# A change to a kernel

A Trainium2 kernel in raw Bass. Each change is traced through the code before it is run; then its result is given, and at the end why.

## The inputs

From the reference program:

~~~python
kernel_name = 'mk_recurrent_d1_jaxref_r8_8d5eb6'
~~~

The reference program's inputs, by name, type and shape:

~~~text
L0_attn_hidden_states: float32 [2, 1024, 512]
L0_attn_W_in: float32 [2048, 512]
L0_attn_conv_w: float32 [1024, 4]
L0_attn_conv_b: float32 [1024]
L0_attn_W_x: float32 [64, 1024]
L0_attn_W_dt: float32 [1024, 32]
L0_attn_b_dt: float32 [1024]
L0_attn_A_log: float32 [1024, 16]
L0_attn_D: float32 [1024]
L0_attn_W_out: float32 [512, 1024]
L0_ffn_gate_w: float32 [512, 8]
L0_ffn_expert_w: float32 [8, 512, 512]
~~~

## The kernel

This version passes the check below. Parts that the changes do not touch are left out, as marked.

~~~python
from contextlib import ExitStack
import concourse.bass as bass
from concourse import mybir
F32 = mybir.dt.float32
I32 = mybir.dt.int32
ALU = mybir.AluOpType
ACT = mybir.ActivationFunctionType
AX_X = mybir.AxisListType.X
P = 128
BATCH, SEQ, H = 2, 1024, 512
D_IN, N, K, R, E = 1024, 16, 4, 32, 8
TOK = BATCH * SEQ
TC = 512
NCH = TOK // TC
PER_ROW = SEQ // TC
NT = D_IN // P
HK = H // P
TT = TC // P
NG = 4
NQ = N // NG
CH = P // NG
NR = P // CH
# ... lines 23 to 27 left out
DECAYS, DRIVES = 4, 2
REP = 16 * NG
PAIRS = NT // 2
SLOTS = 2 * TC // P + E - 1
ROWS = SLOTS * P
START = 1
def is_zero(i):
    return isinstance(i, int) and i == 0
def scan_moe(nc, x, win, wdt0, wx, wring, gate_w, means, a_log, conv_w, conv_b, d_skip,
             w_x7, token_ids, route_consts, bc_dram, xn_rows, order, slot_rows, out):
    with ExitStack() as ctx:
# ... lines 39 to 42 left out
        def sem(name):
            return ctx.enter_context(nc.semaphore(name))
        xnT = sb("xnT", HK, TOK)
        decay = sb("decay", DECAYS * NQ, TC)
        drive = sb("drive", DRIVES * NQ, TC)
        w_ring = sb("w_ring", 2, HK, H)
        w_rec = sb("w_rec", 2 * HK + 2, P)
# ... lines 50 to 54 left out
        xy = sb("xy", 2, NT, TC)
        gate = sb("gate", TC)
        moe = sb("moe", TT, H)
        rep = sb("rep", NR, 2, TC)
        b_all, c_all = sb("b_all", NQ, TC), sb("c_all", NQ, TC)
# ... lines 60 to 69 left out
        y_t = sb("y_t", TC)
# ... lines 71 to 75 left out
        stack = sb("stack", CH)
# ... lines 77 to 80 left out
        e_row = sb("e_row", NCH * SLOTS, dtype=I32)
        tok_now = sb("tok_now", 1, dtype=I32)
        slot_tok = sb("slot_tok", NCH * SLOTS, dtype=I32)
        spare = [moe[:, i, :] for i in range(TT)]
        ident_i, stats, mv = spare[0][:, 0:P], spare[1][:, 0:96], spare[1][:, 96:128]
        stats, mv = stats.rearrange("p (k f) -> p k f", f=6), mv.rearrange("p (k f) -> p k f", f=2)
        nv, nl, nr, nt_, m1 = (spare[1][:, 128 + 16 * k:144 + 16 * k] for k in range(5))
        logit, rank, cmp_ = (spare[2][:, 128 * k:128 * (k + 1)].rearrange("p (t e) -> p t e", e=E) for k in range(3))
        first, both, pos = (spare[0][:, 128 * k:128 * (k + 1)].rearrange("p (t e) -> p t e", e=E) for k in (1, 2, 3))
        ahead, sel = (spare[1][:, 128 * k:128 * (k + 1)].rearrange("p (t e) -> p t e", e=E) for k in (2, 3))
        count, tiles, tile0, tile1 = (spare[2][:, 384 + 32 * k:416 + 32 * k].rearrange("p (c e) -> p c e", e=E)
                                      for k in range(4))
        consts = spare[3][:, 0:2 * P + SLOTS]
        before, ones, slot_no = consts[:, 0:P], consts[:, P:2 * P], consts[:, 2 * P:2 * P + SLOTS]
        r1, r2, e1, e2, e_no = (spare[3][:, lo:lo + n] for lo, n in ((288, 16), (304, 16), (320, 16), (336, 16), (352, 60)))
        logit_T, past = y_t, y_t[:, 0:NCH * SLOTS * E].rearrange("p (c j e) -> p c j e", j=SLOTS, e=E)
        w_x = gate[:, :].rearrange("p (t f) -> p t f", f=SSM)
        second = [y_slot[:, :], x_slot[:, :], res[:, :], xT_slot[:, :, :].rearrange("p k m -> p (k m)")]
# ... lines 99 to 105 stand in the diff
        s_rec = sem("s_rec")
        s_wr = [sem(f"s_wr{s}") for s in range(2)]
        s_bc0 = sem("s_bc0")
        s_bc = sem("s_bc")
        s_rep = [sem(f"s_rep{r}") for r in range(NR)]
# ... lines 111 to 119 left out
        lgT_mm, lgT_ok, lg_mm = sem("lgT_mm"), sem("lgT_ok"), sem("lg_mm")
        lg_d, lg_e = sem("lg_d"), sem("lg_e")
        pick_ok, pos_mm = sem("pick_ok"), sem("pos_mm")
        slot_ok, prob_ok = sem("slot_ok"), sem("prob_ok")
# ... lines 124 to 128 left out
        xt_mm, xt_ev = sem("xt_mm"), sem("xt_ev")
# ... lines 130 to 134 left out
        pad_ok, tap_ok, halo_ok = sem("pad_ok"), sem("tap_ok"), sem("halo_ok")
        conv_ok = sem("conv_ok")
        x_ok = sem("x_ok")
        g_mm, g_ok = sem("g_mm"), sem("g_ok")
        ssm_mm, sq_ok, mean_mm = sem("ssm_mm"), sem("sq_ok"), sem("mean_mm")
# ... lines 140 to 145 stand in the diff
        sum_ok = sem("sum_ok")
        gated = sem("gated")
        f_mm, f_ev = sem("f_mm"), sem("f_ev")
        moe_ok = sem("moe_ok")
        o_mm, o_mul, o_add = sem("o_mm"), sem("o_mul"), sem("o_add")
# ... lines 151 to 160 left out
        def _(sp):
            for i in range(TT):
                sp.dma_start(decay[:, i, :], x_t[i]).then_inc(s_x[0], 16)
            sp.dma_start(x_w[:, :, :].rearrange("p t (k m) -> p t k m", k=HK),
                         win[0:NT, :, 0:HK, :].rearrange("t p k m -> p t k m")).then_inc(s_xw, 16)
            for dst, src in ((a_neg[:, :], a_log), (w_x[:, :, :], wx), (w_gate[:, :, :], gate_w),
# ... lines 167 to 169 left out
                sp.dma_start(dst, src).then_inc(s_const, 16)
            for g in range(1, NCH):
                for i in range(TT):
                    sp.dma_start(decay[:, g * TT + i, :], x_t[g * TT + i]).then_inc(s_x[g], 16)
            sp.dma_start(w_rec[:, :, :], win[0]).then_inc(s_rec, 16)
            sp.wait_ge(tok_zero, 1)
            for c in range(NCH):
                sp.dma_start(order[c].rearrange("(p j) o -> p (j o)", p=P),
                             slot_tok[:, SLOTS * c:SLOTS * (c + 1)]).then_inc(s_zero, 16)
            for k in range(16):
                sp.wait_ge(xn_ok, k + 1)
                sp.dma_start(xn_rows[P * k:P * (k + 1), :], decay[:, k, :]).then_inc(s_xn, 16)
            def load_order(c):
                sp.wait_ge(s_scat, 16 * 2 * TT * (c + 1))
                sp.dma_start(slot_tok[:, SLOTS * c:SLOTS * (c + 1)],
                             order[c].rearrange("(j p) o -> p (j o)", p=P),
                             allow_slow_non_contiguous=True).then_inc(s_list, 16)
            def load_expert(c, j):
                row = sp.value_load(e_row[0:1, SLOTS * c + j:SLOTS * c + j + 1], min_val=0, max_val=P * (E - 1))
                sp.dma_start(w_ring[:, j % 2, :, :], w_rows[bass.ds(row, P), :, :]).then_inc(s_wr[j % 2], 16)
            def load_w_out(slot, half):
                sp.dma_start(w_ring[:, slot, :, :], wring[E + half]).then_inc(s_wr[slot], 16)
            def store_slot(c, j):
                m = SLOTS * c + j
                sp.wait_ge(f_ev, m + 1)
                sp.dma_start(slot_rows[c][P * j:P * (j + 1), :], y_slot[:, :]).then_inc(s_ys, 16)
            def spread(n):
                sp.wait_ge(dt_ok, n + 1)
                for r in range(NR):
                    if n:
                        sp.wait_ge(decay_ok, UNITS * (n - 1) + NQ * (r + 1))
                        sp.wait_ge(drive_ok, UNITS * (n - 1) + NQ * (r + 1))
                    for g in range(NG):
                        sp.dma_start(rep[CH * g:CH * (g + 1), r, :, :],
                                     dtu[CH * r:CH * (r + 1), :, :]).then_inc(s_rep[r], 16)
            def store(c, i):
                k = TT * c + i
                sp.wait_ge(o_add, k + 1)
                sp.dma_start(out_t[k], moe[:, i, :]).then_inc(s_out, 16)
            def load_residual(c, i):
                k = TT * c + i
                sp.wait_ge(comb_ok, TT * (c + 1))
                if k:
                    sp.wait_ge(o_add, k)
                sp.dma_start(res[:, :], x_t[k]).then_inc(s_res, 16)
            def finish_head(c):
                for i in range(TT):
                    load_residual(c, i)
                    if i >= 1:
                        store(c, i - 1)
# ... lines 220 to 229 stand in the diff
                sp.wait_ge(s_bc0, 16 * (c + 1))
                if c:
                    sp.wait_ge(prod_ok, DRIVES + NR * NT * c)
                for k, dst in ((0, b_all), (N, c_all)):
                    for g in range(NG):
                        rows = bc_dram[c, k + NQ * g:k + NQ * (g + 1), :].rearrange("(o q) t -> o q t", o=1)
                        sp.dma_start(dst[CH * g:CH * (g + 1), :, :],
                                     rows.broadcast_to([CH, NQ, TC])).then_inc(s_bc, 16)
# ... lines 238 to 243 stand in the diff
                        store(c - 1, TT - 1)
                    if n < NT * NCH - 1:
                        sp.wait_ge(g_mm, n + 1)
                        if c < NCH - 1:
                            sp.wait_ge(x_mm, NT * (c + 1) + t + 1)
                        if t < NT - 1:
                            sp.wait_ge(dt_mm, n + 2)
                        sp.wait_ge(s_rec, 16 * (n + 1))
                        sp.dma_start(w_rec[:, :, :], win[t + 1]).then_inc(s_rec, 16)
                    if t < NT - 1:
                        spread(n + 1)
                    if t == 3 and c < NCH - 1:
                        load_order(c + 1)
                    if t >= 1:
                        store_slot(c, 2 * t - 2)
                        load_expert(c, 2 * t)
                        store_slot(c, 2 * t - 1)
                        if t < NT - 1:
                            load_expert(c, 2 * t + 1)
                        else:
                            load_w_out(1, 0)
                    elif c:
                        finish_head(c - 1)
                        sp.wait_ge(o_mm, TT * c)
                        for j in range(2):
                            load_expert(c, j)
# ... lines 270 to 272 left out
            sp.wait_ge(s_out, 16 * (TOK // P))
        @block.gpsimd
        def _(pool):
# ... lines 276 to 285 left out
            def gather_slot(c, j):
# ... lines 287 to 296 left out
                pool.sem_inc(tok_seen, 1)
                pool.indirect_dma_start(x_slot[:, :], None, xn_rows[:, :],
                                        bass.IndirectOffsetOnAxis(ap=tok_now[:, 0:1], axis=0)).then_inc(s_gx, 16)
            def gather_pairs(c):
                pool.wait_ge(s_ys, 16 * SLOTS * (c + 1))
# ... lines 302 to 308 left out
            def drives(n, r):
                pool.wait_ge(prod_ok, NR * n + r + 1)
                pool.wait_ge(s_rep[r], REP * (n + 1))
                for q in range(NQ):
                    pool.tensor_tensor(drive[:, NQ * (r % DRIVES) + q, :], rep[:, r, 1, :],
                                       b_all[:, q, :], ALU.mult).then_inc(drive_ok, 1)
            def add_residual(c, i):
                k = TT * c + i
                pool.wait_ge(o_mul, k + 1)
                pool.wait_ge(s_res, 16 * (k + 1))
                pool.tensor_tensor(moe[:, i, :], moe[:, i, :], res[:, :], ALU.add).then_inc(o_add, 1)
            pool.wait_ge(slot_ok, 1)
# ... lines 321 to 324 left out
            for c in range(NCH):
                pool.wait_ge(s_bc, 16 * 2 * NG * (c + 1))
                def body(pr, first, last, c=c):
                    for s in range(2):
                        t = pr * 2 + s
                        n = NT * c + t
                        drives(n, 1)
                        if first and s == 0:
                            if c:
                                gather_pairs(c - 1)
                            drives(n, 2)
                            drives(n, 3)
                            gather_slot(c, 0)
                            drives(n + 1, 0)
# ... lines 339 to 342 left out
                        if first and c:
                            add_residual(c - 1, 2)
                        gather_slot(c, 2 * t - 1)
                        drives(n, 2)
                        if first and c:
                            add_residual(c - 1, 3)
                        drives(n, 3)
                        if first and c < NCH - 1:
                            put_in_order(c + 1)
# ... lines 352 to 358 stand in the diff
                add_residual(NCH - 1, i)
        @block.scalar
        def _(act):
            links = [0]
            for s in (x_ev, x_ok, g_ok):
                act.sem_inc(s, START)
# ... lines 365 to 370 left out
            def copy_transposed(tiles):
                for k in tiles:
                    act.wait_ge(tr_mm, k + 1)
                    act.copy(xnT[:, :, P * k:P * (k + 1)],
                             f_ps[:, k % 2, :].rearrange("p (k t) -> p k t", k=HK)).then_inc(tr_ev, 1)
# ... lines 376 to 382 left out
            def copy_x(c, t):
                j = NT * c + t
                act.wait_ge(conv_ok, START + j)
                act.activation(x_pad[:, 0:K - 1], halo[:, t, :], ACT.Copy).then_inc(pad_ok, 1)
                act.wait_ge(x_mm, j + 1)
                act.copy(x_pad[:, K - 1:], x_ps[:, :]).then_inc(x_ev, 1)
                act.wait_ge(pad_ok, j + 1)
                act.wait_ge(x_ev, START + j + 1)
                act.wait_ge(x_ok, START + j)
                act.activation(z[:, :], x_pad[:, 0:TC], ACT.Identity, scale=cw[:, bass.ds(t * K, 1)],
                               bias=cb[:, bass.ds(t, 1)]).then_inc(tap_ok, 1)
                act.activation(halo[:, t, :], x_pad[:, TC:TC + K - 1], ACT.Copy).then_inc(halo_ok, 1)
            def silu_x(c, t):
                j = NT * c + t
                act.wait_ge(conv_ok, START + j + 1)
                act.activation(xy[:, c % 2, t, :], z[:, :], ACT.Silu).then_inc(x_ok, 1)
# ... lines 399 to 411 left out
            act.activation(logit[:, :, :], logit[:, :, :], ACT.Exp).then_inc(lg_e, 1)
            def step_sizes(n, links_at):
                act.wait_ge(dt_mm, n + 1)
                act.wait_ge(dt_ok, n)
                act.activation(t_e[:, :], dt_ps[:, :], ACT.Abs).then_inc(act_link, 1)
                act.wait_ge(act_link, links_at + 1)
                act.activation(t_e[:, :], t_e[:, :], ACT.Exp, scale=-1.0).then_inc(act_link, 1)
                act.wait_ge(act_link, links_at + 2)
                act.activation(t_l[:, :], t_e[:, :], ACT.Ln, bias=1.0).then_inc(dt_ln, 1)
                if not is_zero(n):
                    for r in range(NR):
                        act.wait_ge(s_rep[r], REP * n)
                act.activation(dt, t_e[:, :], ACT.Identity, bias=1.0).then_inc(dt_ln, 1)
            def decays(c, t, r):
                n = NT * c + t
                act.wait_ge(s_rep[r], REP * (n + 1))
                act.wait_ge(sum_ok, NR * n + r + 1)
                for q in range(NQ):
                    act.activation(decay[:, NQ * r + q, :], rep[:, r, 0, :], ACT.Exp,
                                   scale=a_neg[:, bass.ds(t * UNITS + r * NQ + q, 1)]).then_inc(decay_ok, 1)
            def copy_slot_T(c, j):
# ... lines 433 to 438 left out
                act.copy(xT_slot[:, :, :], f_ps[:, 0, :].rearrange("p (k t) -> p k t", k=HK)).then_inc(xt_ev, 1)
            def copy_slot_y(c, j):
# ... lines 441 to 446 left out
                act.copy(y_slot[:, :], f_ps[:, 1, :]).then_inc(f_ev, 1)
# ... lines 448 to 458 left out
            def mid(c):
# ... lines 460 to 462 left out
                act.activation(t_e[0:SSM, :], o_ps[0:SSM, :], ACT.Square).then_inc(sq_ok, 1)
# ... lines 464 to 473 left out
                if c:
                    copy_slot_y(c - 1, SLOTS - 1)
            def silu_moe(c):
                act.wait_ge(comb_ok, TT * (c + 1))
                act.activation(moe[:, :, :], moe[:, :, :], ACT.Silu).then_inc(moe_ok, 1)
            mid(0)
            for c in range(NCH):
                start = links[0]
                def body(pr, first, last, c=c, start=start):
                    for s in range(2):
# ... lines 484 to 486 left out
                        decays(c, t, 1)
                        late = first and c and c < NCH - 1
                        if late and s == 1:
                            act.preload_act_table_set(SILU)
                            act.wait_ge(o_mm, TT * c)
                            silu_x(c + 1, 0)
                            act.preload_act_table_set(LNEXP)
                        if not (last and s == 1):
                            step_sizes(n + 1, start + 2 * t)
                        mixing = not (first and s == 0)
                        if mixing:
                            copy_slot_T(c, 2 * t - 2)
                        decays(c, t, 2)
                        if c < NCH - 1:
                            copy_x(c + 1, t)
                        decays(c, t, 3)
                        if mixing:
                            copy_slot_y(c, 2 * t - 2)
# ... lines 505 to 510 stand in the diff
                        act.wait_ge(g_mm, n + 1)
                        act.wait_ge(gated, START + n)
                        act.activation(gate[:, :], g_ps[:, :], ACT.Silu).then_inc(g_ok, 1)
                        if c < NCH - 1 and not (late and s == 0):
                            silu_x(c + 1, t)
# ... lines 516 to 523 stand in the diff
                    mid(c + 1)
            copy_slot_T(NCH - 1, SLOTS - 1)
            copy_slot_y(NCH - 1, SLOTS - 1)
            scale_first(NCH - 1)
            act.preload_act_table_set(SILU)
            silu_moe(NCH - 1)
        @block.vector
        def _(dve):
            links = [0]
            def link(ins):
                links[0] += 1
                ins.then_inc(dve_link, 1)
                dve.wait_ge(dve_link, links[0])
            def newton(v, r, t):
                link(dve.tensor_tensor(t, v, r, ALU.mult))
                link(dve.tensor_tensor(t, t, r, ALU.mult))
                link(dve.tensor_scalar(t, t, -0.5, 1.5, ALU.mult, ALU.add))
                link(dve.tensor_tensor(r, r, t, ALU.mult))
            dve.sem_inc(prod_ok, DRIVES)
            for s in (conv_ok, gated):
                dve.sem_inc(s, START)
# ... lines 545 to 549 left out
            def variances(chunks):
# ... lines 551 to 556 left out
                lo, hi = chunks[0] * TT, (chunks[-1] + 1) * TT
                for k in range(lo, hi):
# ... lines 559 to 561 left out
                dve.tensor_scalar(nv[:, lo:hi], mv[:, lo:hi, 1], LN_EPS, None, ALU.add).then_inc(ln_v, 1)
            def normalise(count, lo, hi):
                dve.wait_ge(ln_r, count)
                newton(nv[:, lo:hi], nr[:, lo:hi], nt_[:, lo:hi])
                for k in range(lo, hi):
                    dve.tensor_scalar(decay[:, k, :], decay[:, k, :], mv[:, k, 0:1], nr[:, k:k + 1],
                                      ALU.subtract, ALU.mult).then_inc(xn_ok, 1)
            variances([0])
            normalise(1, 0, TT)
            dve.wait_ge(id_ok, 1)
            link(dve.tensor_reduce(stack[:, :], ident[:, :].rearrange("p (g c) -> p c g", g=NG), AX_X, ALU.add))
            dve.sem_inc(stack_ok, 1)
            dve.wait_ge(a_exp, 1)
            dve.tensor_scalar(a_neg[:, :], a_neg[:, :], -1.0, None, ALU.mult).then_inc(a_ok, 1)
# ... lines 576 to 588 stand in the diff
                        links[0] += 1
                    dve.tensor_tensor(cmp_[:, :, e:E], logit[:, :, e:e + 1].broadcast_to([P, 16, E - e]),
                                      logit[:, :, e:E], ALU.is_ge).then_inc(dve_link, 1)
# ... lines 592 to 597 stand in the diff
                dve.sem_inc(lg_d, 1)
                link(dve.tensor_scalar(first[:, :, :], rank[:, :, :], 1.0, None, ALU.is_le))
                link(dve.tensor_scalar(both[:, :, :], rank[:, :, :], 2.0, None, ALU.is_le))
                dve.sem_inc(pick_ok, 1)
            def route_rows():
                dve.wait_ge(pos_mm, 1)
                earlier = y_ps[:, 0, 0:128].rearrange("p (t e) -> p t e", e=E)
                in_tile = y_ps[:, 0, 128:256].rearrange("p (c j e) -> p c j e", j=TT, e=E)
                ah = ahead[:, :, :].rearrange(per_chunk, j=TT)
# ... lines 607 to 615 left out
                for e in range(1, E):
# ... lines 617 to 619 left out
                for c in range(NCH):
                    link(dve.scalar_tensor_tensor(out=pos[:, TT * c:TT * (c + 1), :],
                                                  in0=tile0[:, c:c + 1, :].broadcast_to([P, TT, E]), scalar=float(P),
                                                  in1=pos[:, TT * c:TT * (c + 1), :], op0=ALU.mult, op1=ALU.add))
                link(dve.tensor_tensor(both[:, :, :], both[:, :, :], first[:, :, :], ALU.subtract))
                for pick, r, row in ((first, r1, row1), (both, r2, row2)):
                    link(dve.tensor_tensor(sel[:, :, :], pick[:, :, :], pos[:, :, :], ALU.mult))
# ... lines 627 to 633 left out
                link(dve.tensor_scalar(e_no, e_no, float(E - 1), float(P), ALU.min, ALU.mult))
                link(dve.tensor_copy(e_row[:, :], e_no))
                dve.sem_inc(slot_ok, 1)
            def route_weights():
                dve.wait_ge(lg_e, 1)
                for pick, e_sum in ((first, e1), (both, e2)):
                    link(dve.tensor_tensor(sel[:, :, :], pick[:, :, :], logit[:, :, :], ALU.mult))
                    link(dve.tensor_reduce(e_sum, sel[:, :, :], AX_X, ALU.add))
                link(dve.tensor_tensor(r1, e1, e2, ALU.add))
                link(dve.reciprocal(r1, r1))
                link(dve.tensor_tensor(p1[:, :], e1, r1, ALU.mult))
                dve.tensor_tensor(p2[:, :], e2, r1, ALU.mult).then_inc(prob_ok, 1)
            def convolve(c, t, at):
                j = NT * c + t
                dve.wait_ge(tap_ok, j + 1)
                for k in range(1, K):
# ... lines 650 to 653 left out
                    last = dve.scalar_tensor_tensor(out=z[:, :], in0=x_pad[:, k:k + TC],
                                                    scalar=cw[:, bass.ds(t * K + k, 1)], in1=z[:, :],
                                                    op0=ALU.mult, op1=ALU.add)
                    last.then_inc(dve_link if k < K - 1 else conv_ok, 1)
            CONV_LINKS = K - 2
            def first_convolutions(lo, hi):
                base = links[0] - CONV_LINKS * lo
                with dve.Fori(lo, hi) as t:
                    convolve(0, t, base + CONV_LINKS * t)
# ... lines 663 to 672 stand in the diff
                dve.scalar_tensor_tensor(out=dt[:, :], in0=dt[:, :], scalar=-1.0, in1=t_e[:, :],
                                         op0=ALU.add, op1=ALU.subtract).then_inc(dve_link, 1)
                dve.wait_ge(dve_link, at + 1)
                dve.tensor_tensor(t_l[:, :], t_l[:, :], dt[:, :], ALU.subtract).then_inc(dve_link, 1)
                dve.wait_ge(dve_link, at + 2)
                dve.scalar_tensor_tensor(out=dt[:, :], in0=dt_ps[:, :], scalar=0.0, in1=t_l[:, :],
                                         op0=ALU.max, op1=ALU.add).then_inc(dve_link, 1)
                dve.wait_ge(dve_link, at + 3)
                dve.wait_ge(x_ok, START + NT * c + t + 1)
                dve.tensor_tensor(u[:, :], dt[:, :], xy[:, c % 2, t, :], ALU.mult).then_inc(dt_ok, 1)
            DT_LINKS = 3
            def quad(c, t, r):
                n = NT * c + t
                m = NR * n + r
                d0, u0 = NQ * r, NQ * (r % DRIVES)
                for q in range(NQ):
                    dve.wait_ge(decay_ok, UNITS * n + NQ * r + q + 1)
                    dve.wait_ge(drive_ok, UNITS * n + NQ * r + q + 1)
                    dve.tensor_tensor_scan(drive[:, u0 + q, :], decay[:, d0 + q, :], drive[:, u0 + q, :],
                                           state[:, bass.ds(t * UNITS + r * NQ + q, 1)],
                                           ALU.mult, ALU.add).then_inc(scan_ok, 1)
                dve.wait_ge(scan_ok, NQ * (m + 1))
                dve.tensor_scalar(state[:, bass.ds(t * UNITS + r * NQ, NQ)], drive[:, u0:u0 + NQ, TC - 1], 1.0, None,
                                  ALU.mult).then_inc(dve_link, 1)
                dve.tensor_tensor(decay[:, d0:d0 + NQ, :], drive[:, u0:u0 + NQ, :], c_all[:, :, :],
                                  ALU.mult).then_inc(prod_ok, 1)
            def gate_tile(c, t, s):
                n = NT * c + t
                dve.wait_ge(sum_ok, DECAYS + NR * (n + 1))
                dve.wait_ge(g_ok, START + n + 1)
                dve.tensor_tensor(xy[:, c % 2, t, :], y_ps[:, s, :], gate[:, :], ALU.mult).then_inc(gated, 1)
            def combine(c):
                for i in range(TT):
                    k = TT * c + i
                    dve.wait_ge(scaled, k + 1)
                    dve.scalar_tensor_tensor(out=moe[:, i, :], in0=second[i], scalar=p2[:, k:k + 1], in1=moe[:, i, :],
                                             op0=ALU.mult, op1=ALU.add).then_inc(comb_ok, 1)
            def out_tile(c, i):
# ... lines 711 to 717 stand in the diff
                link(dve.scalar_tensor_tensor(out=tmp, in0=dt_ps[0:SSM, :], scalar=RMS_EPS, in1=r,
                                              op0=ALU.add, op1=ALU.mult))
                link(dve.tensor_tensor(tmp, tmp, r, ALU.mult))
                link(dve.scalar_tensor_tensor(out=tmp, in0=tmp, scalar=-3.0, in1=r, op0=ALU.add, op1=ALU.mult))
# ... lines 722 to 724 left out
                dve.scalar_tensor_tensor(out=dt_in[0:SSM, :], in0=tmp, scalar=-0.5, in1=o_ps[0:SSM, :],
                                         op0=ALU.mult, op1=ALU.mult).then_inc(dtin_ok, 1)
            def first_step_sizes(c):
                step_sizes(c, 0, links[0])
                links[0] += DT_LINKS
            mid(0)
# ... lines 731 to 736 stand in the diff
                    at = links[0] if first or last else links[0] + (pr - 1) * per_pair
                    for s in range(2):
# ... lines 739 to 750 stand in the diff
                            step_sizes(c, t + 1, at)
                            at = at + DT_LINKS
                        if conv:
                            convolve(c + 1, t, at)
# ... lines 755 to 757 left out
                        if first and s == 0 and c:
                            combine(c - 1)
                        if last and s == 1 and conv:
# ... lines 761 to 767 left out
                        if first and s == 0:
                            if c:
                                out_tile(c - 1, 0)
                                out_tile(c - 1, 1)
# ... lines 772 to 775 left out
                    if last and conv:
                        links[0] = at
                        if (c + 1) % PER_ROW == 0:
                            dve.wait_ge(dve_link, at)
                            link(dve.memset(state[:, :], 0.0))
                        first_step_sizes(c + 1)
                        at = links[0]
                    gate_tile(c, t, 1)
                    if first:
                        links[0] = at
                    elif last:
                        links[0] = at
                    else:
                        links[0] = links[0] + per_pair * (PAIRS - 2)
                in_pairs(dve, body)
            combine(NCH - 1)
            for i in range(TT):
                out_tile(NCH - 1, i)
        @block.tensor
        def _(pe):
            pe.sem_inc(sum_ok, DECAYS)
            pe.wait_ge(id_ok, 1)
            def transposes(tiles):
                for k in tiles:
# ... lines 800 to 802 left out
                    for h in range(HK):
                        last = pe.transpose(f_ps[:, k % 2, P * h:P * (h + 1)], decay[:, k, P * h:P * (h + 1)],
                                            ident[:, :])
                    last.then_inc(tr_mm, 1)
            def router_logits():
                for h in range(HK):
                    for c in range(NCH):
                        last = pe.matmul(g_ps[CH * c:CH * (c + 1), :], w_gate[:, h, :],
                                         xnT[:, h, TC * c:TC * (c + 1)], start=(h == 0), stop=(h == HK - 1))
                last.then_inc(lgT_mm, 1)
            def turn_logits():
                pe.wait_ge(lgT_ok, 1)
                for j in range(TT):
                    last = pe.transpose(dt_ps[:, P * j:P * (j + 1)], logit_T[:, P * j:P * (j + 1)], ident[:, :])
                last.then_inc(lg_mm, 1)
            def count_pairs():
                pe.wait_ge(pick_ok, 1)
                for k, m in enumerate((before, ones)):
                    last = pe.matmul(y_ps[:, 0, P * k:P * (k + 1)], m, both[:, :, :].rearrange("p t e -> p (t e)"),
                                     start=True, stop=True)
                last.then_inc(pos_mm, 1)
            def project_x(c, t, w):
                j = NT * c + t
                pe.wait_ge(x_ev, START + j)
                for h in range(HK):
                    last = pe.matmul(x_ps[:, :], w(h), xnT[:, h, TC * c:TC * (c + 1)],
                                     start=(h == 0), stop=(h == HK - 1))
                last.then_inc(x_mm, 1)
            def add_ssm(c, t, w, first, last):
                pe.wait_ge(x_ok, START + NT * c + t + 1)
                mm = pe.matmul(o_ps[0:SSM, :], w, xy[:, c % 2, t, :], start=first, stop=last)
                if last:
# ... lines 835 to 839 left out
            for t in range(NT):
                project_x(0, t, lambda h: x_w[:, t, P * h:P * (h + 1)])
                if t:
                    add_ssm(0, t - 1, w_x[:, t - 1, :], t == 1, False)
                if t == 0:
                    transposes(range(TT, NCH * TT))
                    pe.wait_ge(tr_ev, NCH * TT)
                elif t == 1:
# ... lines 848 to 876 stand in the diff
                if not (c == 0 and is_zero(j)):
                    pe.wait_ge(xt_ev, m)
                for h in range(HK):
                    last = pe.transpose(f_ps[:, 0, P * h:P * (h + 1)], x_slot[:, P * h:P * (h + 1)], ident[:, :])
                last.then_inc(xt_mm, 1)
            def expert(c, j, slot, loads):
                m = SLOTS * c + j
                pe.wait_ge(s_wr[slot], 16 * loads)
                pe.wait_ge(xt_ev, m + 1)
                if not (c == 0 and is_zero(j)):
                    pe.wait_ge(f_ev, m)
                for h in range(HK):
                    last = pe.matmul(f_ps[:, 1, :], xT_slot[:, h, :], w_ring[:, slot, h, :],
                                     start=(h == 0), stop=(h == HK - 1))
                last.then_inc(f_mm, 1)
# ... lines 892 to 898 stand in the diff
                pe.wait_ge(prod_ok, DRIVES + m + 1)
                for q in range(NQ):
                    last = pe.matmul(y_ps[CH * r:CH * (r + 1), s, :], stack[:, :], decay[:, NQ * r + q, :],
                                     start=False, stop=(q == NQ - 1))
                last.then_inc(sum_ok, 1)
            def mid_means(c):
# ... lines 905 to 907 left out
                pe.wait_ge(sq_ok, c + 1)
                pe.matmul(dt_ps[0:SSM, :], mean_w[0:SSM, :], t_e[0:SSM, :], start=True, stop=True).then_inc(mean_mm, 1)
            def mid_step_sizes(c):
                pe.wait_ge(dtin_ok, c + 1)
# ... lines 912 to 932 stand in the diff
                                add_ssm(c + 1, t - 1, w_rec[:, 2 * HK + 1, 0:SSM], first, False)
                        pe.wait_ge(g_ok, START + n)
                        for h in range(HK):
                            mm = pe.matmul(g_ps[:, :], w_rec[:, HK + h, :], xnT[:, h, TC * c:TC * (c + 1)],
                                           start=(h == 0), stop=(h == HK - 1))
                        mm.then_inc(g_mm, 1)
# ... lines 939 to 947 stand in the diff
                        turn_slot(c, 2 * t - 1)
                        sum_states(c, t, s, 1)
                        expert(c, 2 * t - 1, 1, 8 * c + t)
                        sum_states(c, t, s, 2)
                        if last and s == 1 and c < NCH - 1:
                            mid_means(c + 1)
# ... lines 954 to 965 stand in the diff
    from concourse.bass_utils import run_bass_kernel_spmd
    v = {k.split("_", 2)[2] if k.startswith("L0") else k: np.asarray(a) for k, a in inputs.items()}
    f = np.float32
    w_in = v["W_in"].reshape(2, NT, P, HK, P).transpose(1, 4, 0, 3, 2).reshape(NT, P, 2 * HK, P)
# ... lines 970 to 978 left out
    experts = v["expert_w"].reshape(E, HK, P, H).transpose(0, 2, 1, 3)
    mean_w = np.zeros((SSM, SSM), f)
    for lo, count in ((0, R), (R, N), (R + N, N)):
        mean_w[lo:lo + count, lo:lo + count] = 1.0 / count
    gate_w = np.zeros((H, CH), f)
    gate_w[:, :E] = v["gate_w"]
    consts = np.zeros((P, 2 * P + SLOTS), f)
    consts[:, :P] = np.triu(np.ones((P, P)), 1)
    consts[:, P:2 * P] = 1.0
    consts[:, 2 * P:] = np.arange(SLOTS)
    w_out = v["W_out"].T.reshape(2, HK, P, H).transpose(0, 2, 1, 3)
# ... lines 990 to 1017 left out
~~~

## The check

Each version is built for the chip and then run in the instruction-level simulator with its race detector on. The run must end, and the outputs must be finite and agree with the reference within bounds. A version can fail by a data race, a semaphore race, a deadlock, NaN or inf, wrong values, a read of memory that it has not written, or a refusal by the build. The simulator fills memory that was never written with NaN and refuses most reads of bytes that still belong to an earlier tile. The race detector takes semaphore waits and drains, with what follows from them, as order. Queue order serves between TensorE's matmuls and transposes, except in the row-tile case below; on another engine it does not order a compute instruction's write after an earlier compute instruction's read, whatever the distance. It also counts as data races, when nothing orders them, two engines on one PSUM bank and 32-partition quadrant, reads included; two matmuls from different row tiles of one tiling mode into one bank and quadrant; and two Pool instructions in which different Q7 cores both read or both write the same 16 partitions, the cores being counted from each operand's start partition. A wait on an engine's compute instruction covers its earlier compute instructions. Most reads of SBUF or PSUM bytes last written under another tensor's name are refused, padding included.

## Change 1, to the kernel above

~~~diff
--- before.py
+++ after.py
@@ -99,7 +99,8 @@
         x_w = drive
         y_ps, f_ps = ps("y_ps", 2, TC), ps("f_ps", 2, TC)
         x_ps, g_ps, dt_ps, o_ps = ps("x_ps", TC), ps("g_ps", TC), ps("dt_ps", TC), ps("o_ps", TC)
-        out_bank = [o_ps[:, :], f_ps[:, 0, :], f_ps[:, 1, :], o_ps[:, :]]
+        def out_bank(c, i):
+            return [o_ps[:, :], f_ps[:, 0, :], f_ps[:, 1, :], o_ps[:, :] if c < NCH - 1 else x_ps[:, :]][i]
         s_const = sem("s_const")
         s_x = [sem(f"s_x{g}") for g in range(NCH)]
         s_xw = sem("s_xw")
@@ -140,6 +141,7 @@
         ssm_r, dtin_ok = sem("ssm_r"), sem("dtin_ok")
         dt_mm, dt_ln, dt_ok = sem("dt_mm"), sem("dt_ln"), sem("dt_ok")
         decay_ok = sem("decay_ok")
+        drive0_ok = sem("drive0_ok")
         drive_ok = sem("drive_ok")
         scan_ok = sem("scan_ok")
         prod_ok = sem("prod_ok")
@@ -220,10 +222,6 @@
             def last_slot(c):
                 store_slot(c, SLOTS - 1)
                 load_w_out(0, 1)
-            sp.wait_ge(slot_ok, 1)
-            load_order(0)
-            for j in range(2):
-                load_expert(0, j)
             for c in range(NCH):
                 sp.wait_ge(dtin_ok, c + 1)
                 sp.dma_start(bc_dram[c], dt_in[R:R + 2 * N, :]).then_inc(s_bc0, 16)
@@ -238,6 +236,10 @@
                 spread(NT * c)
                 if c:
                     last_slot(c - 1)
+                else:
+                    load_order(0)
+                    for j in range(2):
+                        load_expert(0, j)
                 for t in range(NT):
                     n = NT * c + t
                     if c and t == 1:
@@ -352,7 +354,8 @@
                         gather_slot(c, 2 * t)
                         if not (last and s == 1):
                             drives(n + 1, 0)
-                drives(NT * c, 0)
+                pool.wait_ge(drive0_ok, c + 1)
+                pool.sem_inc(drive_ok, NQ)
                 in_pairs(pool, body)
             gather_pairs(NCH - 1)
             for i in range(TT):
@@ -505,6 +508,8 @@
                             copy_slot_T(c, 2 * t - 1)
                         elif c:
                             scale_first(c - 1)
+                        if not (last and s == 1):
+                            decays(c, t + 1, 0)
                         act.preload_act_table_set(SILU)
                         if c and not mixing:
                             silu_moe(c - 1)
@@ -516,8 +521,6 @@
                         act.preload_act_table_set(LNEXP)
                         if mixing:
                             copy_slot_y(c, 2 * t - 1)
-                        if not (last and s == 1):
-                            decays(c, t + 1, 0)
                 in_pairs(act, body)
                 links[0] += 2 * (NT - 1)
                 if c < NCH - 1:
@@ -576,13 +579,14 @@
             variances(list(range(1, NCH)))
             normalise(2, TT, NCH * TT)
             per_chunk = "p (c j) e -> p c j e"
-            def route_ranks():
-                dve.wait_ge(lg_mm, 1)
-                link(dve.tensor_copy(logit[:, :, :].rearrange(per_chunk, j=TT),
-                                     dt_ps[:, :].rearrange("p (j c f) -> p c j f", c=NCH, f=CH)[:, :, :, 0:E]))
-                link(dve.tensor_reduce(m1, logit[:, :, :], AX_X, ALU.max))
-                link(dve.memset(rank[:, :, :], 0.0))
-                for e in range(E):
+            def route_ranks(lo, hi):
+                if lo == 0:
+                    dve.wait_ge(lg_mm, 1)
+                    link(dve.tensor_copy(logit[:, :, :].rearrange(per_chunk, j=TT),
+                                         dt_ps[:, :].rearrange("p (j c f) -> p c j f", c=NCH, f=CH)[:, :, :, 0:E]))
+                    link(dve.tensor_reduce(m1, logit[:, :, :], AX_X, ALU.max))
+                    link(dve.memset(rank[:, :, :], 0.0))
+                for e in range(lo, hi):
                     if e:
                         dve.tensor_tensor(cmp_[:, :, 0:e], logit[:, :, e:e + 1].broadcast_to([P, 16, e]),
                                           logit[:, :, 0:e], ALU.is_gt).then_inc(dve_link, 1)
@@ -592,6 +596,8 @@
                     links[0] += 1
                     dve.wait_ge(dve_link, links[0])
                     link(dve.tensor_tensor(rank[:, :, :], rank[:, :, :], cmp_[:, :, :], ALU.add))
+                if hi < E:
+                    return
                 link(dve.tensor_tensor(logit[:, :, :], logit[:, :, :],
                                        m1.rearrange("p (t o) -> p t o", o=1).broadcast_to([P, 16, E]),
                                        ALU.subtract))
@@ -663,10 +669,11 @@
                 links[0] += CONV_LINKS * (hi - lo)
             dve.wait_ge(dve_link, links[0])
             first_convolutions(0, 3)
-            route_ranks()
-            first_convolutions(3, 5)
+            route_ranks(0, E // 2)
+            first_convolutions(3, 4)
+            route_ranks(E // 2, E)
+            first_convolutions(4, NT)
             route_rows()
-            first_convolutions(5, NT)
             def step_sizes(c, t, at):
                 n = NT * c + t
                 dve.wait_ge(dt_ln, 2 * (n + 1))
@@ -711,7 +718,7 @@
                 k = TT * c + i
                 dve.wait_ge(o_mm, k + 1)
                 dve.wait_ge(moe_ok, c + 1)
-                dve.tensor_tensor(moe[:, i, :], out_bank[i], moe[:, i, :], ALU.mult).then_inc(o_mul, 1)
+                dve.tensor_tensor(moe[:, i, :], out_bank(c, i), moe[:, i, :], ALU.mult).then_inc(o_mul, 1)
             def mid(c):
                 dve.wait_ge(ssm_r, c + 1)
                 r, tmp = t_l[0:SSM, :], y_t[0:SSM, :]
@@ -731,6 +738,11 @@
             first_step_sizes(0)
             for c in range(NCH):
                 dve.wait_ge(s_bc, 16 * 2 * NG * (c + 1))
+                dve.wait_ge(s_rep[0], REP * (NT * c + 1))
+                if c:
+                    dve.wait_ge(prod_ok, DRIVES + NR * NT * c)
+                dve.tensor_tensor(drive[:, 0:NQ, :], rep[:, 0, 1:2, :].broadcast_to([P, NQ, TC]), b_all[:, :, :],
+                                  ALU.mult).then_inc(drive0_ok, 1)
                 conv = CONV_LINKS if c < NCH - 1 else 0
                 per_pair = 2 * (NR + DT_LINKS + conv)
                 def body(pr, first, last, c=c, conv=conv, per_pair=per_pair):
@@ -739,12 +751,12 @@
                         t = pr * 2 + s
                         quad(c, t, 0)
                         at = at + 1
-                        if s == 1:
-                            gate_tile(c, t - 1, 0)
                         if first and s == 1 and c:
                             out_tile(c - 1, 2)
                         quad(c, t, 1)
                         at = at + 1
+                        if not (first and s == 0):
+                            gate_tile(c, t - 1, 1 - s)
                         if first and s == 1 and c:
                             out_tile(c - 1, 3)
                         if not (last and s == 1):
@@ -848,29 +860,31 @@
                     router_logits()
                 elif t == 2:
                     turn_logits()
-                elif t == 4:
-                    count_pairs()
+            count_pairs()
             def step_sizes(n, w):
                 if not is_zero(n):
                     pe.wait_ge(dt_ok, n)
                 pe.matmul(dt_ps[:, :], w, dt_in[:, :], start=True, stop=True).then_inc(dt_mm, 1)
-            def out_tile(c, i):
+            def out_tile(c, i, lo=0, hi=NT):
                 k = TT * c + i
                 if i == 0:
-                    if c:
-                        pe.wait_ge(o_mul, k)
-                    pe.wait_ge(gated, START + NT * (c + 1))
-                    pe.wait_ge(s_wr[1], 16 * 8 * (c + 1))
-                    pe.wait_ge(s_wr[0], 16 * 9 * (c + 1))
-                elif i == 1:
-                    pe.wait_ge(xt_ev, SLOTS * (c + 1))
-                    pe.wait_ge(f_ev, SLOTS * (c + 1))
-                elif i == 3:
-                    pe.wait_ge(o_mul, k - 2)
-                for t in range(NT):
-                    last = pe.matmul(out_bank[i], xy[:, c % 2, t, P * i:P * (i + 1)], w_ring[:, 1 - t // HK, t % HK, :],
+                    pe.wait_ge(gated, START + NT * c + hi)
+                if lo == 0:
+                    if i == 0:
+                        if c:
+                            pe.wait_ge(o_mul, k)
+                        pe.wait_ge(s_wr[1], 16 * 8 * (c + 1))
+                        pe.wait_ge(s_wr[0], 16 * 9 * (c + 1))
+                    elif i == 1:
+                        pe.wait_ge(xt_ev, SLOTS * (c + 1))
+                        pe.wait_ge(f_ev, SLOTS * (c + 1))
+                    elif i == 3 and c < NCH - 1:
+                        pe.wait_ge(o_mul, k - 2)
+                for t in range(lo, hi):
+                    last = pe.matmul(out_bank(c, i), xy[:, c % 2, t, P * i:P * (i + 1)], w_ring[:, 1 - t // HK, t % HK, :],
                                      start=(t == 0), stop=(t == NT - 1))
-                last.then_inc(o_mm, 1)
+                if hi == NT:
+                    last.then_inc(o_mm, 1)
             def turn_slot(c, j):
                 m = SLOTS * c + j
                 pe.wait_ge(s_gx, 16 * (m + 1))
@@ -892,7 +906,8 @@
             def skip(c, t, s):
                 n = NT * c + t
                 pe.wait_ge(diag_ok, n + 1)
-                pe.wait_ge(gated, START + n - s)
+                if not is_zero(n):
+                    pe.wait_ge(gated, START + n - 1)
                 pe.matmul(y_ps[:, s, :], diag[:, :], xy[:, c % 2, t, :], start=True, stop=False).then_inc(skip_mm, 1)
             def sum_states(c, t, s, r):
                 m = NR * (NT * c + t) + r
@@ -912,21 +927,25 @@
                 step_sizes(NT * c, w_dt0[:, :])
             mid_means(0)
             mid_step_sizes(0)
+            def next_inputs(c, t, n, last):
+                pe.wait_ge(s_rec, 16 * (n + 1))
+                if not last:
+                    step_sizes(n + 1, w_rec[:, 2 * HK, :])
+                if c < NCH - 1:
+                    project_x(c + 1, t, lambda h: w_rec[:, h, :])
             pe.wait_ge(stack_ok, 1)
             for c in range(NCH):
                 def body(pr, first, last, c=c):
                     for s in range(2):
                         t = pr * 2 + s
                         n = NT * c + t
-                        pe.wait_ge(s_rec, 16 * (n + 1))
-                        if not (last and s == 1):
-                            step_sizes(n + 1, w_rec[:, 2 * HK, :])
+                        if not (first and s == 1):
+                            next_inputs(c, t, n, last and s == 1)
                         if not (first and s == 0):
                             if first and c:
                                 pe.wait_ge(o_mul, TT * (c - 1) + 3)
                             turn_slot(c, 2 * t - 2)
                         if c < NCH - 1:
-                            project_x(c + 1, t, lambda h: w_rec[:, h, :])
                             if not (first and s == 0):
                                 if first and c:
                                     pe.wait_ge(o_mul, TT * c)
@@ -939,9 +958,11 @@
                         skip(c, t, s)
                         if first and s == 0:
                             for r in range(NR):
+                                if r == 2:
+                                    next_inputs(c, t + 1, n + 1, False)
+                                sum_states(c, t, s, r)
                                 if c:
                                     out_tile(c - 1, r)
-                                sum_states(c, t, s, r)
                             continue
                         expert(c, 2 * t - 2, 0, 9 * c + t)
                         sum_states(c, t, s, 0)
@@ -954,12 +975,17 @@
                             turn_slot(c, SLOTS - 1)
                             mid_step_sizes(c + 1)
                             expert(c, SLOTS - 1, 0, 9 * c + NT)
+                        elif last and s == 1:
+                            turn_slot(c, SLOTS - 1)
+                            expert(c, SLOTS - 1, 0, 9 * c + NT)
+                            for i in range(2):
+                                out_tile(c, i, 0, NT - 1)
                         sum_states(c, t, s, 3)
                 in_pairs(pe, body)
-            turn_slot(NCH - 1, SLOTS - 1)
-            expert(NCH - 1, SLOTS - 1, 0, 9 * (NCH - 1) + NT)
+            for i in range(2, TT):
+                out_tile(NCH - 1, i, 0, NT - 1)
             for i in range(TT):
-                out_tile(NCH - 1, i)
+                out_tile(NCH - 1, i, NT - 1, NT)
 def kernel(**inputs):
     import numpy as np
     import concourse.bacc as bacc
~~~

### Trace

1. The hunks in order.
- `out_bank(c, i)`: tile 3 of the last chunk moves from `o_ps` to `x_ps`.
- New semaphore `drive0_ok`.
- SP: `wait_ge(slot_ok, 1)`, `load_order(0)` and two `load_expert` move behind `spread(0)`; the `slot_ok` wait goes.
- Pool: `drives(NT*c, 0)` becomes a wait on `drive0_ok` plus `sem_inc(drive_ok, NQ)`.
- ACT: `decays(c, t+1, 0)` moves ahead of the Silu of `gate`.
- DVE: `route_ranks` split; convolutions reordered before `route_rows`; a DVE multiply writes `drive[:, 0:NQ]`; `gate_tile` moves behind `quad(c, t, 1)` of the next tile.
- PE: `count_pairs` moves behind the loop; `out_tile` takes ranges; `skip` waits for `gated` n-1; `next_inputs` placed earlier or later; the tail is interleaved.

2. SP. Does `load_expert(0, j)` read `e_row` before it is written? `e_row` comes from `route_rows`, which ends in `dve.sem_inc(slot_ok, 1)`. SP now first runs `sp.wait_ge(dtin_ok, 1)`, the `bc_dram` stores, `spread(0)` with `wait_ge(dt_ok, 1)`, then `load_order(0)` with `wait_ge(s_scat, 128)`. The scatter sits on Pool, which prints `pool.wait_ge(slot_ok, 1)` first, so `s_scat` at 128 follows `slot_ok`. DVE's `mid(0)` also follows `route_rows` in its stream, and its links wait on earlier DVE work. `e_row` is covered.

3. Does the SP move deadlock? Pool waits `slot_ok`, scatters, then `s_bc` at 128. SP issues the bc loads before `load_order(0)`, and Pool's scatters precede the chunk loop without any printed need of `load_order`. ACT and PE reach `mid(0)` from the convolutions and the routing, without `load_order` or `load_expert`. No cycle appears.

4. DVE start order. `convolve(0, 3)` to `convolve(0, 7)` now run before `route_rows`. `route_ranks(4, 8)` sits after tile 3. ACT's line `logit ... Exp` waits for `lg_d` in a place left out; ACT runs `copy_x(0, t)` in some loop. If that Exp stands between tiles, it must not stand before tile 3's work that DVE needs. Formerly ranks preceded tile 3, now tile 3 precedes half. The printed line stands after `silu_x` and lines 399 to 411, which are left out, so the exact place is not decided here. With an Exp after all convolutions there is no cycle. `first_convolutions` takes `links[0]` as base and ends by adding 2 per tile, so splits keep the counts.

5. `count_pairs` after the loop: waits `pick_ok` 1, which DVE raises after `route_ranks(4, 8)`, after tile 3. PE by then has issued all eight `project_x`. DVE then needs `pos_mm` in `route_rows` after tile 7. PE's last `add_ssm(0, 7)` and its position are in part left out; `x_ok` of tile 7 needs convolutions only. No cycle. `y_ps[:, 0]` is read by DVE in `route_rows`; the first `skip` writes that bank, formerly behind a wait for `gated >= START`, which DVE's `sem_inc` at its start already meets. Now `skip` at n = 0 has only `diag_ok`. Does something order it after `route_rows`? PE ran `mid_step_sizes(0)` with `wait_ge(dtin_ok, 1)`, raised by DVE's `mid(0)` after `route_rows`. That covers it.

6. `skip` at n: bank s = t % 2. Bank s was last read by `gate_tile` n-2, giving `gated` START + n - 1. Old wait: START + n - s, thus START + n for s = 0. New wait START + n - 1 = two tiles back done. For n = 2: gate 0 done, `gated` = 2 = START + 1. Correct. At chunk start n = 8: waits 8, gates 0 to 6 done; bank 0 held tile 6. Correct. In `out_tile`, `xy` needs the gates of the tiles below `hi`.

7. The gate position. In `body` after `quad(c, t, 1)`, `gate_tile(c, t-1, 1-s)` waits `sum_ok >= DECAYS + NR*n`, that is tile t-1's four sums, and `g_ok >= START + n`. Does PE reach the sums of t-1 without needing something DVE does later? PE for t-1 needs prod 0 to 3 of t-1, all issued. PE then `skip(c, t)` needs `gated` n-1 = tile t-2, fine. PE's `g_mm` for tile t waits `g_ok >= START + n`, so `g_ps` of t-1 was read. ACT's Silu of `gate` for t waits `gated >= START + n`, tile t-1 gated.

8. ACT's new order. For t, `decays(c, t+1, 0)` comes before ACT's wait for `gated`. It needs `s_rep[0] >= REP*(n+2)` and `sum_ok >= NR*(n+1)+1`; with START offset 4, that means sum 4(n+1)+1-4 = 4n+1 sums done, tile t quad 0. SP's `spread(n+1)` waits `dt_ok` n+2, `decay_ok` 32n... NQ=4: UNITS n + 4(r+1), for quad r of tile n, and `drive_ok` the same. DVE's `dt_ok` n+2 comes from `step_sizes(c, t+1)`, after `gate_tile(c, t-1)`. That gate needs `g_ok` for t-1, issued by ACT in t-1's body after `decays(c, t, 0)`. ACT in t-1 waits `gated` of t-2, done by DVE after `quad(c, t-1, 1)`. Pieces needed: `decays(c, t-1, 1)`, earlier on ACT. `decays(c, t, 0)` in ACT body t-1 needs `dt_ok` for t, which DVE gives in body t-1 after `gate_tile(t-2)`, whose `g_ok` came in ACT body t-2. No cycle.

9. `spread` r = 0 also waits `drive_ok >= UNITS*n + NQ`; fine. SP's order: before `spread(n+1)` come `g_mm >= n+1`, `x_mm` and `dt_mm >= n+2`. PE's `g_mm` n+1 needs `g_ok` START+n. All earlier.

10. PE's first body, c >= 1, t = 0. `next_inputs(c, 0)`, then gate matmul, `skip`, then r = 0,1: sums with `out_tile(c-1, r)`; at r = 2 `next_inputs(c, 1, n+1)`, waiting `s_rec >= 16*(n+2)`. SP's reload for t = 1's weights is issued after `g_mm` n+1, `x_mm` 8(c+1)+1, `dt_mm` n+2, all issued by PE before. SP at t = 0 before that: `last_slot(c-1)`, `spread(8c)`. `add_ssm` for t = 1 reads `w_rec[:, 2*HK+1]` at n+1 later; the next load waits `g_mm` n+2, which is after it. `step_sizes(n+2)` there waits `dt_ok >= n+1`... called with n+2: `wait dt_ok >= n+2`, DVE's step for t = 1, issued in DVE body t = 0 after `quad(c, 0, 1)`. DVE needs sums? `quad` needs `decay_ok`, `drive_ok`. ACT `decays(c, 0, 1)` needs `sum_ok` 4n+2, past. `dt_ok` for n+1 needs ACT `dt_ln` and `dt_mm` n+2, done by PE in the first `next_inputs`. ACT's `step_sizes(n+1)` waits `s_rep[r] >= REP*(n+1)` for spread n. Fine.

11. `project_x(c+1, 1)` at r = 2 waits `x_ev >= START + 8(c+1)+1`, tile 0 copied by ACT `copy_x(c+1, 0)`. ACT does that after `decays(c, 0, 2)`, needing `sum_ok >= NR*n+3`, past sums by the 4 offset, and `copy_x` waits `conv_ok >= START + j`, chunk c's last convolution, done. It also waits `x_ok >= START + 8(c+1)`, that is chunk c's last `silu_x`. Met. On ACT, `step_sizes(n+1)` precedes, needing `dt_mm`, done. PE sums r = 0 and 1 need `prod_ok`, from DVE `quad` 0 and 1. DVE's `combine`, `out_tile` calls: `out_tile(c-1, 0)` sits in DVE tile 0, needing `o_mm`, which PE gives after sums 0; DVE's printed position is after `step_sizes` and `convolve(c+1, 0)`. `convolve(c+1, 0)` needs `tap_ok`. Could `dt_ok` for t = 1 be behind `out_tile`? No, it is ahead. What of `out_tile(c-1, 1)` on PE waiting `xt_ev`/`f_ev` 16c..., from ACT `mid(c)`'s `copy_slot_y(c-1, SLOTS-1)`; issued. PE `out_tile(c-1, 0)` waits `o_mul >= 4(c-1)`, old; `gated >= START + 8c`: tile 7 of c-1, by `gate_tile(c, t, 1)` at DVE body end.

12. `out_tile(c-1, 3)` on PE waits `o_mul >= k-2` = 4(c-1)+1: DVE's `out_tile(c-1, 0)`, issued after `combine(c-1)` and `moe_ok`. `combine` needs `scaled`, from ACT `scale_first(c-1)`, after `decays(c, 0, 3)`, then ACT now has `decays(c, 1, 0)` before `silu_moe(c-1)`. That needs `spread(8c+1)` r = 0, `sum_ok >= 4(n+1)+1`, i.e. sum r = 0 of tile n. SP at t = 0: `spread(n+1)` follows the `w_rec` load; it needs `dt_ok` n+2, `decay_ok`, `drive_ok` of quads of tile n, r up to 3: `drives(n, 3)`. Pool at tile 0: `drives(n,1)`, then `gather_pairs(c-1)`, `drives(n,2)`, `drives(n,3)`; drives r wait `prod_ok` NR*n + r + 1 against offset 2 (DRIVES), so quad r-2 done. `drives(n, 3)` needs quad 1, no more. `gather_pairs` needs `s_ys`, issued in `last_slot`. Of that spread `decays(c,1,0)` needs only `s_rep[0]`. So no cycle.

13. `drive` by DVE. `drive[:, 0:NQ]` for quad 0 at chunk start: the last reader is the prod multiply of quad 2 of tile 8c-1, covered by `prod_ok >= 2 + 4*8c` on all. `rep[:, 0, 1]` arrives per `s_rep[0] >= 16*4... REP*(8c+1)`; `b_all` by `s_bc`. Operands: `rep[:, 0, 1:2, :]` broadcast to [P, 4, TC], legal shape. `drive` aliases `x_w` at c = 0; PE's `project_x` reads ended before the DVE convolutions of tile 7 via ACT. `sem_inc(drive_ok, NQ)` on Pool: is it ordered against earlier `drive_ok` increments by Pool `tensor_tensor`? The sequencer can fire `sem_inc` before earlier engine work completes. At c >= 1 Pool's earlier drives are `drives(8c-1, 3)`, bringing 16*8c. `drive0_ok >= c+1` follows `prod_ok` of every quad, which waited those `drive_ok` values. So the increment is ordered. DVE's wait `drive_ok >= UNITS*n + q + 1` is met by a single +4; its own write is then covered by `drive0_ok` through Pool.

14. Does any reader of `b_all` get overwritten? SP reloads `b_all` after `prod_ok >= 2 + 32c`; the DVE multiply precedes quad 0's prod on the same engine, so covered. SP's `rep` reuse waits `drive_ok >= UNITS*(n-1)+4`, via Pool after `drive0_ok`. Covered. Next `drives(n, 1)` on Pool after the `sem_inc`: waits `prod_ok >= 4n+2`, `s_rep[1]`.

Pool `drives(n+1, 0)` writes slots 0 to 3 after `prod_ok >= 4(n+1)+1`, quad 2 of n. Fine.

15. PE's tail, c = 3, t = 7. After sum 2: `turn_slot(3, 15-ish last)`, `expert(last)`, then `out_tile(3, i, 0, 7)` for i = 0, 1, then `sum_states(.., 3)`. `out_tile(3, 0, 0, 7)` waits `gated >= START + 24 + 7`: tile 6's gate, which DVE issues after `quad(3, 7, 1)`. Good, needs sums of tile 6 only. It waits `o_mul >= 12`, DVE's `out_tile(2, 3)`, early in chunk 3. `s_wr[1] >= 16*32`: SP's `load_w_out(1, 0)` at t = 7 after `store_slot(c, 13)`, needing `f_ev`. `s_wr[0] >= 16*36`: `last_slot(3)` must be issued by SP; it waits `f_ev` of the last slot, m + 1 = SLOTS*4. SP's lines after the loop are left out in part (270 to 272). ACT's `copy_slot_y(3, last)` stands after ACT's loop: `copy_slot_T(NCH-1, SLOTS-1)` then `copy_slot_y`. ACT must first finish body t = 7: `decays(3,7,3)`, `copy_slot_y(c, 12)`, `copy_slot_T(c, 13)`, then Silu with `g_mm` and `gated >= START + 31`, tile 6: done, then `copy_slot_y(c, 13)`. `decays(3, 7, 3)` needs `sum_ok` past. So ACT reaches the end without sum 3 of tile 7. `expert` waits `xt_ev` by ACT after the loop. No cycle: DVE's `quad(3,7,3)` does not wait on PE.

16. Banks of the tail. `out_tile(3, 1)` writes `f_ps[:, 0]` with `xt_ev >= SLOTS*4`; tile 2 uses `f_ps[:, 1]`, `f_ev >= SLOTS*4`, waited at i = 1. Tile 0 uses `o_ps`: it held `mid(3)` results, read by ACT (Square) and DVE (`o_ps[0:SSM]`); covered by `o_mul >= 12`? `out_tile(2, ·)` used it in between. Tile 3 uses `x_ps`: last written by `project_x(3, 7)` in chunk 2, read by ACT `copy_x`. Is that read ordered before PE's write? `add_ssm(3, 7)` in PE waits `x_ok >= START + 32`, raised by `silu_x(3, 7)` after `copy_x(3, 7)` on ACT, with `conv_ok` in between. Covered. `project_x` does not run at c = 3.

17. Open accumulation groups: four groups in four banks, with sum 3 in `y_ps[:, 1]`. No shared bank, so `first_mm` clears nothing else. Completion: `out_tile(3, i, 7, 8)` waits `gated >= START + 32` at i = 0 and raises `o_mm` in order. The `o_mul` wait at i = 3 drops for the last chunk, with its own bank. `out_tile(3, 2)` in DVE reads `out_bank(c, i)` consistently.

18. `xy` reads by `out_tile(c, .., 0, 7)`: gates 0 to 6 complete, `gated` counted on DVE in order. `gate_tile(3, 7)` writes another t row. Next, `gate_tile` overwrites `xy[t-1]`, which `skip` and step sizes `u` read: `skip` of t-1 precedes `sum_states`, waited. `u` is DVE's own earlier read; waits on `sum_ok` reach it.

19. Links. `gate_tile` adds none to `dve_link`, so `at` is unchanged. `y_t` and `t_l` are untouched. ACT's earlier `decays(c, t+1, 0)` writes `decay[:, 0:4]`, last read by PE sum r = 0 of t, waited by `sum_ok >= 4n+5`; DVE's scan read it before that prod. At ACT body end `copy_slot_y(c, 2t-1)` now follows these decays. PE `expert(c, 2t-1)` comes after sum 1, needing nothing from them.

20. Weighing. No printed line leaves a read or write open. The riskiest new access is the tail's write of `x_ps`, closed by `add_ssm`'s `x_ok` wait; the next is DVE's write of `drive`, closed by `prod_ok` and Pool's `drive0_ok` wait. What remains is ordering in left-out lines, notably where ACT waits `lg_d`. The forecast is a pass.

Verdict before the run: it passes the check (chance of passing: 70 in 100).

### Result

The version failed with a data race.

~~~text
RaceCondition: Single-core race (core 0)
WRITE(gate) without proper synchronization with prior op READ(gate) which is DVE instruction #410, but this WRITE is only synchronized with DVE instructions through #403.
Prior Instruction I-7758 : DVE TensorTensor wait:S[g_ok]>=8 out=[dt.float32@xy_set+3072:[[8192, 128], [1, 512]]] in=[dt.float32@y_ps_set:[[1024, 128], [1, 512]], dt.float32@gate_set:[[512, 128], [1, 512]]] op=AluOpType.mult  update:S[gated]++1
Current Instruction I-4532 : ACT Activation wait:S[gated]>=8 out=[dt.float32@gate_set:[[512, 128], [1, 512]]] in=[dt.float32@g_ps_set:[[512, 128], [1, 512]], 0, 1, 0] func=ActivationFunctionType.Silu  update:S[g_ok]++1
~~~

## Trying a fix

The READ is DVE's `gate_tile` of tile 6 (`g_ok` >= START + 6 + 1 = 8, `xy` offset 3072 = 6*512). The WRITE is ACT's Silu of tile 7, whose wait `gated` >= START + 7 = 8 should count gates 0 to 6. The change added `gate_tile(c, t - 1, 1 - s)` to both halves of a body but kept the unconditional `gate_tile(c, t, 1)` at the body's end. Tiles 1, 3 and 5 are therefore gated twice, and `gated` already stands at 1 + 9 = 10 before tile 6's gate. Earlier Silus are shielded: `decays(c, t + 1, 0)` needs `spread`, whose `dt_ok` follows the gate on DVE. Tile 7 has no such call. The repair must restore one gate per tile, keeping the deferred order: the closing gate belongs only in the last body. That also corrects the counts that `skip` and PE's `out_tile` use.

~~~diff
--- before.py
+++ after.py
@@ -793,5 +793,6 @@
                         first_step_sizes(c + 1)
                         at = links[0]
-                    gate_tile(c, t, 1)
+                    if last:
+                        gate_tile(c, t, 1)
                     if first:
                         links[0] = at
~~~

Each chunk now gates tiles 0 to 6 in the following tile and tile 7 at its end: eight increments, so `gated` >= 8 means tile 6's read is done. The gate adds no links, so `at` is unchanged. The new risk is a wait that passed only because of the surplus counts: `skip` or the split `out_tile` could now stall. Their printed waits need only gates that DVE reaches without them. Later chunks and the interleaved tail remain untested, so a hidden fault is possible. Chance of passing: 82 in 100.

The patched version passed the check.

The pass confirms the duplicate call as the fault: each tile is now gated once, so the counts mean tiles again; it was not run on a chip. The patch cures it without adding a wait, and gives up no part of the change: the later gate, the split `out_tile` and the tail stay. "Both halves of a body" is false for the first pair, where `if not (first and s == 0)` skips one. The other hunks were not tested alone.

## Why change 1 failed

A count wait stands for particular work only while each piece raises the semaphore by the amount that the threshold assumes. In the passing original each tile was gated once, so `START + n` named the tiles before n.

The values could be wrong on a chip: the Trainium skill's architecture page says engines synchronize only through semaphores, so tile 6 may be multiplied by tile 7's gate (not run).

The trace in hindsight. Step 1 wrote that `gate_tile` "moves behind `quad(c, t, 1)`", and step 7 took one call per tile from that. Step 11 even cites "`gate_tile(c, t, 1)` at DVE body end", yet never sets it beside the new call. That line carries no condition, and the diff does not touch it. Running two pairs by hand gives tiles 0, 1, then 1, 2, 3, which shows the duplicate.

Steps 6, 7, 11, 15 and 18 read `gated` as the number of distinct tiles done, so what they draw from that count does not follow in the failing version. Step 17 names only the threshold `START + 32`, but with eleven increments a chunk the count passes it before chunk 3 begins, so that wait does not cover tile 7's gate there. Step 7's last sentence, that ACT's Silu for t waits for "tile t-1 gated", is the one the message refutes. Step 8 reads the count the same way, but it argues only that there is no deadlock, and an early release does not break that. In step 15, the `gated >= START + 31` wait does not show "tile 6: done", since the extra increments accumulate over chunks. In the patched version the count has the meaning those steps gave it.

Step 8 also names START for the `sum_ok` offset of 4, which is DECAYS, and prints "32n" for `UNITS n`. The index `t * UNITS + r * NQ + q` with NR = NQ = 4 points to 16, as step 13's count of 16*8c uses. Step 11's "16c" for `xt_ev` and `f_ev` should be 15c, since `SLOTS` is 8 + 8 - 1 = 15. Step 20's "No printed line leaves a read or write open" is false, and its doubt about `lg_d` was spent on the wrong place.

To carry over. When a change adds a call that carries a semaphore increment, look for the old call in the unchanged lines, and recount the increments per tile over two loop trips and the last against each waiter's threshold.
